# A change to a kernel

A Trainium2 kernel in raw Bass. Each change is traced through the code before it is run; then its result is given, and at the end why.

## The inputs

The reference program's inputs, by name, type and shape:

~~~text
L0_attn_hidden_states: float32 [2, 4096, 256]
L0_attn_Wq: float32 [256, 256]
L0_attn_Wk: float32 [256, 256]
L0_attn_Wv: float32 [256, 256]
L0_attn_Wo: float32 [256, 256]
L0_attn_norm_w: float32 [32]
L0_ffn_Wg: float32 [8, 256, 256]
L0_ffn_Wu: float32 [8, 256, 256]
L0_ffn_Wd: float32 [8, 256, 256]
L0_ffn_Wr: float32 [256, 8]
L0_ffn_temperature: float32 [1]
~~~

## The kernel

This version passes the check below. Parts that the changes do not touch are left out, as marked.

~~~python
import math
from contextlib import ExitStack
import concourse.bass as bass
from concourse import mybir
B, S, HID = 2, 4096, 256
H, D = 8, 32
E, INNER = 8, 256
P = 128
KT = HID // P
HG = H * D // P
HPG = H // HG
MT = INNER // P
ROWS = 256
BLOCKS = S // ROWS
TILES = B * ROWS // P
TOK = TILES * P
VA = D + 1
C = 64
PAIR = 2 * VA
LN_EPS = 1e-5
RMS_EPS = 1e-5
DENOM_EPS = 1.0
CENTER = 1.0 / math.e
LOWER = 0.5 - math.log(4.0 / 3.0)
UPPER = 0.5
TINY = 1e-8
STEPS = [
    [("xt", 0), ("xt", 1)],
    [],
    [("kv", 0), ("q", 0)],
    [],
    [("q", 1), ("kv", 1)],
    [("keep_x1",)],
    [("kt", 0), ("kt", 1)],
    [],
    [("su", 0), ("su", 1)],
    [],
    [("s", 0), ("s", 1)],
    [],
    [("o", 0), ("norm_stats", 0), ("o", 1)],
    [],
    [("norm_stats", 1)],
    [("norm_apply", 0)],
    [("ot", 0)],
    [("norm_apply", 1), ("carry",)],
    [("wo", 0), ("ot", 1)],
    [("ln2_stats", 0)],
    [("wo", 1), ("ln2_add", 0)],
    [("ln2_stats", 1)],
    [("ln3_stats", 0)],
    [("ln2_add", 1), ("ln3_stats", 1)],
    [("ln3_apply", 0)],
    [("ln3_norm", 1)],
    [("ft", 0), ("ft", 1), ("ft_out", 0), ("ft_out", 1)],
    [],
]
FIRST_PE = [("xt", 0), ("kv", 0), ("q", 0), ("xt", 1), ("su", 0), ("kv", 1), ("kt", 0), ("kt", 1), ("s", 0), ("q", 1), ("su", 1),
            ("o", 0), ("s", 1), ("o", 1), ("ot", 0), ("wo", 0), ("ot", 1), ("wo", 1), ("ft", 0), ("ft", 1)]
FIRST_ACT = [("high", "wkv"), ("xt", 0), ("high", "wq"), ("high", "wo"), ("unit", 0), ("unit", 1), ("kv", 0), ("q", 0), ("xt", 1),
             ("unit", 2), ("unit", 3), ("unit", 4), ("unit", 5), ("unit", 6), ("kv", 1), ("kt", 0), ("kt", 1), ("unit", 7),
             ("unit", 8), ("q", 1), ("unit", 9), ("unit", 10), ("o", 0), ("unit", 11), ("unit", 12), ("unit", 13), ("unit", 14),
             ("unit", 15), ("o", 1), ("unit", 16), ("ot", 0), ("unit", 17), ("unit", 18), ("unit", 19), ("wo", 0), ("ot", 1),
             ("unit", 20), ("unit", 21), ("wo", 1), ("unit", 22), ("unit", 23), ("ft_out", 0), ("ft_out", 1)]
FIRST_DVE = [("x_stats", 0), ("x_norm", 0), ("low", "wkv"), ("xt", 0), ("x_stats", 1), ("scale", "wo"), ("low", "wq"),
             ("x_norm", 1), ("low", "wo"), ("xt", 1), ("unit", 0), ("su", 0), ("unit", 1), ("unit", 2), ("unit", 3), ("unit", 4),
             ("unit", 5), ("unit", 6), ("s", 0), ("unit", 7), ("unit", 8), ("su", 1), ("unit", 9), ("norm_stats", 0), ("s", 1),
             ("unit", 10), ("unit", 11), ("unit", 12), ("unit", 13), ("norm_apply", 0), ("norm_stats", 1), ("unit", 14),
             ("ot", 0), ("unit", 15), ("unit", 16), ("unit", 17), ("norm_apply", 1), ("ln2_stats", 0), ("ot", 1), ("ln2_add", 0),
             ("ln3_stats", 0), ("ln2_stats", 1), ("unit", 18), ("ln2_add", 1), ("ln3_stats", 1), ("ln3_norm", 0), ("unit", 19),
             ("ln3_norm", 1), ("ft_out", 0), ("ft_out", 1), ("unit", 20), ("unit", 21)]
FIRST_POOL = [("x_stats", 0), ("x_stats", 1), ("norm_stats", 0), ("norm_stats", 1), ("carry", 0), ("ln2_stats", 0), ("ln2_stats", 1),
              ("ln3_stats", 0), ("ln3_stats", 1)]
FIRST_WARM = {("kv", 0): 6, ("s", 1): 2, ("o", 1): 5, ("ot", 0): 5, ("wo", 0): 6, ("ot", 1): 3, ("wo", 1): 6, ("ft", 0): 20}
ROUTER, ROUTER_T = ("r",), ("rt",)
def psum_steps(steps):
    return [s for after in steps for s in after
            if s[0] in ("xt", "q", "kv", "kt", "s", "o", "su", "ot", "wo", "ft")] + [ROUTER, ROUTER_T]
PSUM_STEPS, FIRST_PSUM_STEPS = psum_steps(STEPS), FIRST_PE + [ROUTER, ROUTER_T]
N_PSUM = len(PSUM_STEPS)
def build_program(nc, x, wq_t, wkv_t, wo_t, norm_w, wg, wu, wd, wr, temperature, out):
    f32, f32r = mybir.dt.float32, mybir.dt.float32r
    ALU, ACT, AX = mybir.AluOpType, mybir.ActivationFunctionType, mybir.AxisListType
    ctx = ExitStack()
    with ctx:
        def sb(name, shape, dt=f32):
            return ctx.enter_context(nc.sbuf_tensor(name, shape, dt))
        def sem(name):
            return ctx.enter_context(nc.semaphore(name))
        w_hi = sb("w_hi", [P, 3 * E, 2, 256], f32r)
        w_lo = sb("w_lo", [P, 3 * E, 2, 256], f32r)
        wq_hi, wq_lo = sb("wq_hi", [P, KT, HID], f32r), sb("wq_lo", [P, KT, HID], f32r)
        wkv_hi, wkv_lo = sb("wkv_hi", [P, KT, 2 * HID], f32r), sb("wkv_lo", [P, KT, 2 * HID], f32r)
        wo_hi, wo_lo = sb("wo_hi", [P, HG, HID], f32r), sb("wo_lo", [P, HG, HID], f32r)
        wr_pad = sb("wr_pad", [P, KT, D])
        nw = sb("nw", [P, HG])
        temp = sb("temp", [P, 1])
        half_inv_t = sb("half_inv_t", [P, 1])
        xs = sb("xs", [P, TILES, HID])
        rows = sb("rows", [P, TILES, HID])
        xt_hi, xt_lo = sb("xt_hi", [P, KT, TOK], f32r), sb("xt_lo", [P, KT, TOK], f32r)
        q_t = sb("q_t", [P, HG, TOK])
        k_sb = sb("k_sb", [P, TILES, H * D])
        v_sb = sb("v_sb", [P, TILES, H, VA])
        kz = sb("kz", [P, 2, HG, 2, 2 * P])
        shared = sb("shared", [P, TILES * HID])
        probs = [flat.rearrange("p (r b n c) -> p r b n c", r=2, b=2, c=C)
                 for flat in (rows[:, :, :].rearrange("p t n -> p (t n)"), shared[:, :])]
        o_n = shared[:, :].rearrange("p (a b h d) -> p a b h d", a=2, b=2, h=H)
        fin = shared[:, :].rearrange("p (t n) -> p t n", t=TILES)
        state = sb("state", [P, 5, B, HG, PAIR])
        o_sb0 = sb("o_sb0", [P, 2, H, VA])
        o_sq = sb("o_sq", [P, 2, H, VA])
        ot_hi, ot_lo = ([xt[:, p, :].rearrange("p (b n) -> p b n", b=B) for p in range(2)] for xt in (xt_hi, xt_lo))
        x1 = sb("x1", [P, TILES, HID])
        o_sb = [o_sb0[:, :, :, :], x1[:, :, :].rearrange("p t n -> p (t n)")[:, 0:2 * H * VA]
                .rearrange("p (b h v) -> p b h v", b=2, h=H)]
        ft_hi, ft_lo = sb("ft_hi", [P, KT, TOK], f32r), sb("ft_lo", [P, KT, TOK], f32r)
        h_hi, h_lo = sb("h_hi", [P, 2, MT, TOK], f32r), sb("h_lo", [P, 2, MT, TOK], f32r)
        late = sb("late", [P, 3072])
        h_f = late[:, 0:1024].rearrange("p (m n) -> p m n", m=MT)
        acc = late[:, 1024:2048].rearrange("p (t n) -> p t n", t=TILES)
        x1_kept = late[:, 2048:3072].rearrange("p (t n) -> p t n", t=TILES)
        bn1, bn2, bn3, bn4 = (sb(f"bn{n}", [P, TILES, 6]) for n in (1, 2, 3, 4))
        mv1, mv2, mv3, mv4 = (sb(f"mv{n}", [P, TILES, 2]) for n in (1, 2, 3, 4))
        var1, var2, var3, var4 = (sb(f"var{n}", [P, TILES]) for n in (1, 2, 3, 4))
        rstd1, rstd2, rstd3, rstd4 = (sb(f"rstd{n}", [P, TILES]) for n in (1, 2, 3, 4))
        shift1, shift3, shift4 = (sb(f"shift{n}", [P, TILES]) for n in (1, 3, 4))
        den2, ssq = sb("den2", [P, 2, H]), sb("ssq", [P, 2, H])
        rms_f = rms_in = sb("rms_in", [P, 2, 2, H])
        ident = sb("ident", [P, P])
        causal = sb("causal", [P, 1, C])
        odd_even = sb("odd_even", [P, 2])
        before = sb("before", [P, 1, E, E])
        minus_half, minus_one = sb("minus_half", [P, 2, H]), sb("minus_one", [P, TILES])
        ln_eps = sb("ln_eps", [P, TILES])
        euler = sb("euler", [P, TILES, E])
        inh = tanh = sb("tanh", [P, TILES, E])
        off, neg_off, dist, zone, below = (sb(n, [P, TILES, E]) for n in ("off", "neg_off", "dist", "zone", "below"))
        fallback, rank = (sb(n, [P, TILES, E]) for n in ("fallback", "rank"))
        expo = cube = off
        nearer, as_near = sb("nearer", [P, TILES, E, E]), sb("as_near", [P, TILES, E, E])
        diag = as_near[:, :, :, :].rearrange("p t a b -> p (t a b)")[:, 0:HPG * VA].rearrange("p (j v) -> p j v", j=HPG)
        rz = nearer[:, :, :, :].rearrange("p t a b -> p (t a b)")[:, 0:P]
        kinds = sb("kinds", [P, 2, TILES, E])
        sums, guarded, chosen = (sb(n, [P, 2, TILES]) for n in ("sums", "guarded", "chosen"))
        route = sb("route", [P, TILES, E])
        def bank(name):
            return ctx.enter_context(nc.psum_tensor(name, [P, 512], f32))
        gate_ps = bank("gate_ps")
        up_ps = [bank(f"up_ps{m}") for m in range(MT)]
        down_ps = bank("down_ps")
        att_ps = ctx.enter_context(nc.psum_tensor("att_ps", [P, 4, 512], f32))
        def counter(name, per_block, before_first=0):
            return sem(name), per_block, before_first
        x_loaded = counter("x_loaded", 32)
        out_stored = counter("out_stored", 32, 32)
        att_done = counter("att_done", N_PSUM)
        xn_ready = counter("xn_ready", TILES)
        xt_hi_ready = counter("xt_hi_ready", KT)
        xt_ready = counter("xt_ready", KT)
        q_ready = counter("q_ready", HG)
        k_ready = counter("k_ready", 2)
        v_ready = counter("v_ready", 2)
        kz_ready = counter("kz_ready", 2)
        prob_ready = counter("prob_ready", 2)
        o_own_done = counter("o_own_done", 2)
        o_copied = counter("o_copied", 2)
        o_squared = counter("o_squared", 2)
        rms_in_ready = counter("rms_in_ready", 2)
        rms_ready = counter("rms_ready", 2)
        on_ready = counter("on_ready", 2)
        state_ready = counter("state_ready", 2)
        state_carried = counter("state_carried", 1)
        ot_hi_ready = counter("ot_hi_ready", 2)
        ot_ready = counter("ot_ready", 2)
        wo_copied = counter("wo_copied", 2)
        centred = counter("centred", 2)
        x1_ready = counter("x1_ready", 2)
        x1n_ready = counter("x1n_ready", 2)
        last_out_ready = sem("last_out_ready")
        fin_ready = counter("fin_ready", 2)
        x1_copied = counter("x1_copied", 1)
        ft_hi_ready = counter("ft_hi_ready", 2)
        ft_ready = counter("ft_ready", 2)
        moments_ready = [counter(f"moments{n}_ready", k) for n, k in ((1, 2), (2, 2), (3, 2), (4, 2))]
        rstd_ready = [counter(f"rstd{n}_ready", k) for n, k in ((1, 2), (2, 2), (3, 2), (4, 2))]
        rz_copied = counter("rz_copied", 1)
        tanh_ready = counter("tanh_ready", 1)
        dist_ready = counter("dist_ready", 1)
        fallback_ready = counter("fallback_ready", 1)
        rank_ready = counter("rank_ready", 1)
        route_ready = counter("route_ready", 1)
        gate_done = counter("gate_done", 2 * E)
        up_done = counter("up_done", 2 * E)
        silu_ready = counter("silu_ready", 2 * E)
        h_ready = counter("h_ready", 2 * E)
        h_hi_ready = counter("h_hi_ready", 2 * E)
        h_lo_ready = counter("h_lo_ready", 2 * E)
        down_done = counter("down_done", 2 * E)
        down_copied = counter("down_copied", 2)
        acc_scaled = counter("acc_scaled", 2)
        down_read = counter("down_read", 2 * (E - 1))
        out_ready = counter("out_ready", 2)
        att_w_loaded = [sem(f"att_w_loaded{n}") for n in range(3)]
        small_loaded = sem("small_loaded")
        x_first = [sem(f"x_first{p}") for p in range(2)]
        stage_loaded = [sem(f"stage_loaded{n}") for n in range(8)]
        w_hi_ready = sem("w_hi_ready")
        w_ready = sem("w_ready")
        wo_scaled = sem("wo_scaled")
        wr_ready = sem("wr_ready")
        temp_ready = sem("temp_ready")
        const_ready = sem("const_ready")
        quarters_begun = sem("quarters_begun")
        dve_own, pool_own = sem("dve_own"), sem("pool_own")
        def reach(eng, count, block, k):
            s, per_block, first = count
            base, offset = block
            value = offset * per_block + k + first
            if isinstance(base, int):
                if base * per_block + value > first:
                    eng.wait_ge(s, base * per_block + value)
            else:
                eng.wait_ge(s, base * per_block + value)
        READ_OUT = {ROUTER: (rz_copied, 1), ROUTER_T: (tanh_ready, 1)}
        for n in range(KT):
            READ_OUT["xt", n] = (xt_ready, n + 1)
        for n in range(HG):
            READ_OUT["q", n] = (q_ready, n + 1)
        for p in range(2):
            READ_OUT["kv", p] = (v_ready, p + 1)
            READ_OUT["kt", p] = (kz_ready, p + 1)
            READ_OUT["s", p] = (prob_ready, p + 1)
            READ_OUT["o", p] = (o_copied, p + 1)
            READ_OUT["su", p] = (state_ready, p + 1)
            READ_OUT["ot", p] = (ot_ready, p + 1)
            READ_OUT["wo", p] = (wo_copied, p + 1)
            READ_OUT["ft", p] = (ft_ready, p + 1)
        def psum_order(a):
            return FIRST_PSUM_STEPS if isinstance(a[0], int) and a[0] + a[1] == 0 else PSUM_STEPS
        def number_of(step, a):
            return psum_order(a).index(step)
        def att_half(step, a):
            n = number_of(step, a) % 2
            columns = {"q": 512, "kv": 512, "s": 512, "su": B * HG * PAIR, "o": B * HPG * VA}.get(step[0], 256)
            if step[0] == "q" and not is_first(a):
                return att_ps[:, 2 * n, :]
            return att_ps[:, 2 * n:2 * n + 2, 0:256 if is_first(a) and step[0] == "q" else columns]
        def is_first(a):
            return psum_order(a) is FIRST_PSUM_STEPS
        def prob_of(p, a):
            return probs[1 - p if is_first(a) else p]
        def is_last(f):
            return isinstance(f[0], int) and sum(f) == BLOCKS - 1
        def down_banks(f):
            return [down_ps[:, :]] + ([att_ps[:, n, :] for n in range(4)] if is_last(f) else [])
        def down_bank(e, p, f):
            banks = down_banks(f)
            return banks[(2 * e + p) % len(banks)]
        def down_is_read(eng, d, f):
            if d < 2:
                reach(eng, down_copied, f, d + 1)
            else:
                reach(eng, down_read, f, d - 1)
        UNITS = 3 * E
        def unit_src(u):
            return (wg, wu, wd)[u % 3][u // 3, :, :].rearrange("(k p) n -> p k n", p=P)
        STAGES = [4, 5, 6, 7, 1, 2, 0, 3] * 2 + [4, 5, 0, 1, 2, 3, 4, 5]
        def unit_raw(u):
            n = STAGES[u]
            flat = late[:, 512 * n:512 * n + 512] if n < 6 else x1[:, 2 * n - 12:2 * n - 10, :].rearrange("p t n -> p (t n)")
            return flat.rearrange("p (k n) -> p k n", k=2)
        def unit_loads(u):
            return 16 * STAGES[:u + 1].count(STAGES[u])
        def stage_free(u):
            earlier = [v for v in range(u) if STAGES[v] == STAGES[u]]
            return ATT_W + earlier[-1] + 1 if earlier else {1: 1, 2: 1, 0: 2, 3: 3}.get(STAGES[u], 0)
        wq_raw = late[:, 0:512].rearrange("p (k n) -> p k n", k=KT)
        wkv_raw = late[:, 512:1536].rearrange("p (k n) -> p k n", k=KT)
        wo_raw = late[:, 1536:2048].rearrange("p (k n) -> p k n", k=HG)
        ATT_W = 3
        def rows_of(dram, b, row):
            return dram[b, bass.ds(row, ROWS), :].rearrange("(c p) n -> p c n", p=P)
        def halves(ap):
            return ap.rearrange("p (a n) -> p a n", a=2)
        def tiles_of(tensor, b):
            return tensor[:, b:TILES:B, :]
        def out_add(engine, eng, p, f):
            ts = slice(2 * p, 2 * p + 2)
            reach(eng, x1_copied, f, 1)
            reach(eng, fin_ready, f, p + 1)
            engine.tensor_tensor(x1_kept[:, ts, :], x1_kept[:, ts, :], fin[:, ts, :], ALU.add).then_inc(out_ready[0], 1)
# ... lines 293 to 295 left out
            def load_x(row):
                for b in range(B):
                    sp.dma_start(tiles_of(xs, b), rows_of(x, b, row)).then_inc(x_loaded[0], 16)
            def store_out(block, row, last=False):
                for p in range(2):
                    if last and p == 1:
                        sp.wait_ge(last_out_ready, 1)
                    else:
                        reach(sp, out_ready, block, p + 1)
                    sp.dma_start(out[:, bass.ds(row + p * P, P), :].rearrange("b p n -> p b n"),
                                 x1_kept[:, 2 * p:2 * p + 2, :]).then_inc(out_stored[0], 16)
            def load_first(p):
                sp.dma_start(xs[:, 2 * p:2 * p + 2, :], x[:, p * P:p * P + P, :].rearrange("b p n -> p b n"))\
                    .then_inc(x_first[p], 16)
# ... lines 310 to 333 left out
        def _(pe):
            def products(dst, pairs, before_low=None):
                terms = [(lhs, r_hi) for lhs_parts, (r_hi, _) in pairs for lhs in lhs_parts]
                low_terms = [(l_hi, r_lo) for (l_hi, _), (_, r_lo) in pairs]
                for n, (lhs, rhs) in enumerate(terms + low_terms):
                    if n == len(terms) and before_low:
                        before_low()
                    last = nc.tensor.matmul(dst, lhs, rhs, start=n == 0, stop=n == len(terms + low_terms) - 1)
                return last
            def with_state(p, dst, b, x, i):
                half, tok, c = slice(64 * x, 64 * x + 64), (2 * p + b) * P + C * i, b * HPG * VA + x * PAIR
                for g in range(HG):
                    last = nc.tensor.matmul(dst[C * g:C * g + C, i, c:c + PAIR], q_t[half, g, tok:tok + C],
                                            state[half, 2 * p + i, b, g, :], start=b == 0 and x == i, stop=b == B - 1 and x != i)
                return last
# ... lines 349 to 361 left out
            def o_other(p, dst, a):
                reach(pe, o_own_done, a, p + 1)
                pe.sem_inc(quarters_begun, 1)
                for b in range(B):
                    for x in range(2):
                        last = with_state(p, dst, b, x, 1 - x)
                return last
            def warm(count):
                for _ in range(count):
                    nc.tensor.matmul(gate_ps[:, 0:P], ident[:, :], ident[:, :], start=True, stop=True)
            def att_step(step, a):
                if step not in PSUM_STEPS:
                    return
                kind, dst, number = step[0], att_half(step, a), number_of(step, a)
                if number >= 2:
                    count, k = READ_OUT[psum_order(a)[number - 2]]
# ... lines 378 to 381 left out
                if kind == "xt":
                    if is_first(a):
                        p = step[1]
                        pe.wait_ge(xn_ready[0], 2 * p + 2)
                        for k in range(KT):
                            for t in range(2):
                                last = nc.tensor.transpose(dst[:, k, t * P:t * P + P], rows[:, 2 * p + t, k * P:k * P + P],
                                                           ident[:, :])
                    else:
                        k = step[1]
                        reach(pe, xn_ready, a, TILES)
                        for t in range(TILES):
                            last = nc.tensor.transpose(dst[:, t // 2, t % 2 * P:t % 2 * P + P],
                                                       rows[:, t, k * P:k * P + P], ident[:, :])
                elif kind == "q":
                    def q_products(out_ap, g, c):
                        return products(out_ap, [((wq_hi[:, k, g * P:g * P + P], wq_lo[:, k, g * P:g * P + P]),
                                                  (xt_hi[:, k, c], xt_lo[:, k, c])) for k in range(KT)])
                    if is_first(a):
                        p = step[1]
# ... lines 402 to 404 left out
                    else:
                        reach(pe, xt_ready, a, KT)
                        last = q_products(dst, step[1], slice(0, TOK))
                elif kind == "kv":
                    p = step[1]
                    reach(pe, xt_ready, a, p + 1 if is_first(a) else KT)
                    for b in range(B):
                        t = slice((2 * p + b) * P, (2 * p + b) * P + P)
                        last = products(dst[:, b, :], [((xt_hi[:, k, t], xt_lo[:, k, t]), (wkv_hi[:, k, :], wkv_lo[:, k, :]))
                                                       for k in range(KT)])
                elif kind == "kt":
                    p = step[1]
# ... lines 417 to 421 left out
                elif kind == "s":
                    p = step[1]
                    reach(pe, q_ready, a, p + 1 if is_first(a) else HG)
                    reach(pe, kz_ready, a, p + 1)
                    pe.sem_inc(quarters_begun, 1)
                    for b in range(B):
                        for n in range(2 * HG):
                            g, j = divmod(n, 2)
                            for i in range(2):
                                for r in range(2):
                                    half, c = slice(64 * r, 64 * r + 64), b * P + C * i
                                    tok = 2 * p * P + c
                                    last = nc.tensor.matmul(dst[C * i:C * i + C, r, (4 * b + n) * C:(4 * b + n) * C + C],
                                                            kz[half, p, g, j, c:c + C], q_t[half, g, tok:tok + C],
                                                            start=True, stop=True)
                elif kind == "o":
                    p = step[1]
                    reach(pe, prob_ready, a, p + 1)
                    reach(pe, v_ready, a, p + 1)
                    reach(pe, state_ready, a, p + 1)
                    pe.sem_inc(quarters_begun, 1)
                    o_own(p, dst, a).then_inc(o_own_done[0], 1)
                    if is_first(a):
                        warm(1)
                        last = o_other(p, dst, a)
                    elif p == 0:
                        return
                    else:
                        o_other(0, att_half(("o", 0), a), a).then_inc(att_done[0], 1)
                        last = o_other(1, dst, a)
                elif kind == "su":
                    p = step[1]
                    if psum_order(a)[number - 2][0] != "kv":
                        reach(pe, v_ready, a, p + 1)
                    pe.sem_inc(quarters_begun, 1)
                    for b in range(B):
                        for g in range(HG):
                            for x in range(2):
                                for i in range(2):
                                    chunk, c, out_c = slice(C * i, C * i + C), g * P + 64 * x, (b * HG + g) * PAIR
                                    h = g * HPG + 2 * x
                                    last = nc.tensor.matmul(dst[64 * x:64 * x + 64, i, out_c:out_c + PAIR],
                                                            k_sb[chunk, 2 * p + b, c:c + 64], v_sb[chunk, 2 * p + b, h:h + 2, :],
                                                            start=True, stop=True)
                elif kind == "ot":
                    p = step[1]
                    reach(pe, on_ready, a, p + 1)
                    for b in range(B):
                        by_group = dst[:, b, :].rearrange("p (g i c) -> p i g c", g=HG, i=2)
                        for i in range(2):
                            last = nc.tensor.transpose(by_group[:, i, :, :], o_n[:, p, b, i * HPG:i * HPG + HPG, :], ident[:, :])
                elif kind == "wo":
                    p = step[1]
                    reach(pe, ot_ready, a, p + 1)
                    for b in range(B):
                        last = products(dst[:, b, :],
                                        [((ot_hi[p][:, b, g * P:g * P + P], ot_lo[p][:, b, g * P:g * P + P]),
                                          (wo_hi[:, g, :], wo_lo[:, g, :])) for g in range(HG)])
                elif kind == "ft":
                    p = step[1]
                    reach(pe, x1n_ready, a, p + 1 if is_first(a) else 2)
                    for k in range(KT):
                        for t in range(2):
                            last = nc.tensor.transpose(dst[:, k, t * P:t * P + P], rows[:, 2 * p + t, k * P:k * P + P], ident[:, :])
                elif kind == "r":
                    reach(pe, ft_ready, a, 2)
                    for n, (k, part) in enumerate((k, part) for k in range(KT) for part in (ft_hi, ft_lo)):
                        for t in range(TILES):
                            last = nc.tensor.matmul(dst[D * t:D * t + D, 0, 0:P], wr_pad[:, k, :],
                                                    part[:, k, t * P:t * P + P].bitcast(f32), start=n == 0, stop=n == 2 * KT - 1)
                elif kind == "rt":
                    reach(pe, rz_copied, a, 1)
                    last = nc.tensor.transpose(dst[:, 0, 0:P], rz, ident[:, :])
                last.then_inc(att_done[0], 1)
            def up(e, m, f):
                c = slice(m * P, m * P + P)
                def into(dst, n):
                    return products(dst[:, :], [((w_hi[:, 3 * e + n, k, c], w_lo[:, 3 * e + n, k, c]),
                                                 (ft_hi[:, k, :], ft_lo[:, k, :])) for k in range(KT)],
                                    before_low=lambda: reach(pe, ft_ready, f, 2))
                reach(pe, ft_hi_ready, f, 2)
                reach(pe, silu_ready, f, 2 * e + m)
                into(gate_ps, 0).then_inc(gate_done[0], 1)
                reach(pe, h_ready, f, 2 * e + m - 1)
                into(up_ps[m], 1).then_inc(up_done[0], 1)
            def down(e, p, f):
                reach(pe, h_lo_ready, f, 2 * e + 2)
                earlier = 2 * e + p - len(down_banks(f))
                if earlier >= 0:
                    down_is_read(pe, earlier, f)
                elif earlier == -len(down_banks(f)):
                    reach(pe, down_read, f, 0)
                else:
                    reach(pe, rz_copied, f, 1)
                dst = down_bank(e, p, f)
                for t in range(2):
                    c = slice((2 * p + t) * P, (2 * p + t) * P + P)
                    last = products(dst[:, t * HID:t * HID + HID],
                                    [((h_hi[:, e % 2, m, c], h_lo[:, e % 2, m, c]),
                                      (w_hi[:, 3 * e + 2, m, :], w_lo[:, 3 * e + 2, m, :])) for m in range(MT)])
                last.then_inc(down_done[0], 1)
            def attention(n, a):
                for step in STEPS[n]:
                    att_step(step, a)
            def first_expert(a, f):
                attention(0, a)
                for m in range(MT):
                    up(1, m, f)
                    if m > 0:
                        attention(2 * m, a)
                    down(0, m, f)
                    attention(2 * m + 1, a)
            def rest(a, f):
                for e in range(2, E):
                    for m in range(MT):
                        up(e, m, f)
                        attention(4 * e - 4 + 2 * m, a)
                        down(e - 1, m, f)
                        attention(4 * e - 3 + 2 * m, a)
                up(0, 0, a)
                att_step(ROUTER, a)
                down(E - 1, 0, f)
                att_step(ROUTER_T, a)
                up(0, 1, a)
                down(E - 1, 1, f)
            pe.wait_ge(const_ready, 1)
            warm(14)
            for step in FIRST_PE:
                warm(FIRST_WARM.get(step, 0))
                if step == ("kv", 0):
                    pe.wait_ge(w_ready, 1)
                if step == ("q", 0):
                    pe.wait_ge(w_ready, 2)
                if step == ("wo", 0):
                    pe.wait_ge(w_ready, ATT_W)
                att_step(step, (0, 0))
# ... lines 558 to 575 left out
                    down(e - 1, 0, f)
                up(e, 1, f)
                if e == E - 1:
                    down(e - 1, 0, f)
                down(e - 1, 1, f)
            down(E - 1, 0, f)
            down(E - 1, 1, f)
        @block_scope.scalar
        def _(act):
            def copy(dst, src):
                return nc.scalar.activation(dst, src, ACT.Copy)
            def ln_apply(n, k, a, dst, src, tiles, shift, rstd):
                reach(act, rstd_ready[n - 1], a, k)
                for t in tiles:
                    last = nc.scalar.activation(dst[:, t, :], src[:, t, :], ACT.Identity, bias=shift[:, t:t + 1],
                                                scale=rstd[:, t:t + 1])
                return last
            def normalise_x(a):
                for t in range(TILES):
                    ln_apply(1, 2, a, rows, xs, [t], shift1, rstd1).then_inc(xn_ready[0], 1)
            def normalise_out(p, f):
                ln_apply(4, p + 1, f, fin, fin, range(2 * p, 2 * p + 2), shift4, rstd4).then_inc(fin_ready[0], 1)
            def att_step(step, a):
                kind = step[0]
                if step in PSUM_STEPS and kind not in ("s", "su", "ft"):
                    reach(act, att_done, a, number_of(step, a) + 1)
                    src = att_half(step, a)
                half = slice(2 * P * step[1], 2 * P * step[1] + 2 * P) if len(step) > 1 else None
                if kind == "xt":
                    copy(xt_hi[:, :, half] if is_first(a) else halves(xt_hi[:, step[1], :]), src).then_inc(xt_hi_ready[0], 1)
                elif kind == "q":
                    copy(q_t[:, :, half] if is_first(a) else q_t[:, step[1], :], src).then_inc(q_ready[0], 1)
                elif kind == "kv":
                    ts = slice(2 * step[1], 2 * step[1] + 2)
                    copy(k_sb[:, ts, :], src[:, :, 0:HID]).then_inc(k_ready[0], 1)
                    copy(v_sb[:, ts, :, 0:D], src[:, :, HID:2 * HID].rearrange("p b (h d) -> p b h d", h=H))\
                        .then_inc(v_ready[0], 1)
                elif kind == "kt":
                    for j in range(2):
                        last = nc.scalar.activation(kz[:, step[1], :, j, :], src, ACT.Copy, scale=odd_even[:, j:j + 1])
                    last.then_inc(kz_ready[0], 1)
                elif kind == "o":
                    p = step[1]
                    reach(act, on_ready, a, p - 1)
                    if is_first(a) and p == 1:
                        act.wait_ge(w_ready, ATT_W + 12)
                    for i in range(2):
                        last = copy(o_sb[p][:, :, i * HPG:i * HPG + HPG, :],
                                    src[:, i, :].rearrange("p (b j v) -> p b j v", b=B, j=HPG))
                    last.then_inc(o_copied[0], 1)
                    reach(act, rms_in_ready, a, p)
                    reach(act, o_copied, a, p + 1)
                    nc.scalar.activation(o_sq[:, :, :, :], o_sb[p], ACT.Square).then_inc(o_squared[0], 1)
                elif kind == "ot":
                    copy(ot_hi[step[1]], src).then_inc(ot_hi_ready[0], 1)
                elif kind == "wo":
                    p = step[1]
                    copy(rows[:, 2 * p:2 * p + 2, :], src)\
                        .then_inc(wo_copied[0], 1)
                elif kind == "ft_out":
                    p = step[1]
                    reach(act, att_done, a, number_of(("ft", p), a) + 1)
                    reach(act, up_done, a, 0)
                    copy(ft_hi[:, :, p * 2 * P:(p + 1) * 2 * P], att_half(("ft", p), a))\
                        .then_inc(ft_hi_ready[0], 1)
                elif kind == "ln3_apply":
                    p = step[1]
                    ln_apply(3, p + 1, a, rows, x1, range(2 * p, 2 * p + 2), shift3, rstd3).then_inc(x1n_ready[0], 1)
                elif kind == "r":
                    reach(act, rank_ready, a, 0)
                    copy(rz, src[:, 0, 0:P]).then_inc(rz_copied[0], 1)
            def router_tanh(a):
                reach(act, att_done, a, number_of(ROUTER_T, a) + 1)
                reach(act, fallback_ready, a, 0)
                logit = att_half(ROUTER_T, a)[:, 0, 0:P].rearrange("p (t e) -> p t e", t=TILES)[:, :, 0:E]
                nc.scalar.activation(tanh[:, :, :], logit, ACT.Tanh, scale=half_inv_t[:, 0:1]).then_inc(tanh_ready[0], 1)
            def keep_x1(f):
                reach(act, x1_ready, f, 2)
                reach(act, out_stored, f, 0)
                copy(x1_kept[:, :, :], x1[:, :, :]).then_inc(x1_copied[0], 1)
            def silu(e, m, f):
                reach(act, gate_done, f, 2 * e + m + 1)
                reach(act, h_lo_ready, f, 2 * e + m - 1)
                nc.scalar.activation(h_f[:, m, :], gate_ps[:, :], ACT.Silu).then_inc(silu_ready[0], 1)
            def copy_down(p, f):
                reach(act, down_read, f, 0)
                reach(act, down_done, f, p + 1)
                copy(acc[:, 2 * p:2 * p + 2, :], halves(down_bank(0, p, f))).then_inc(down_copied[0], 1)
            def high(e, m, f):
                reach(act, h_ready, f, 2 * e + m + 1)
                reach(act, down_done, f, 2 * e - 2)
                copy(h_hi[:, e % 2, m, :], h_f[:, m, :]).then_inc(h_hi_ready[0], 1)
            def attention(n, a, f=None):
                for step in STEPS[n]:
                    if step[0] == "keep_x1":
                        if f is not None:
                            keep_x1(f)
                    else:
                        att_step(step, a)
            def high_of_unit(u):
                act.wait_ge(stage_loaded[STAGES[u]], unit_loads(u))
                copy(w_hi[:, u, :, :], unit_raw(u)).then_inc(w_hi_ready, 1)
            def first_expert(a, f, done):
                if a is not None:
                    attention(0, a, f)
                silu(1, 0, f)
                high(1, 0, f)
                copy_down(0, f)
                if a is not None:
                    attention(1, a, f)
                silu(1, 1, f)
                high(1, 1, f)
                if a is not None:
                    attention(2, a, f)
                if done is not None:
                    normalise_out(0, done)
                copy_down(1, f)
                if a is not None:
                    attention(3, a, f)
                if done is not None:
                    normalise_out(1, done)
            def rest(a, f, more=True):
                for e in range(2, E):
                    for m in range(MT):
                        silu(e, m, f)
                        attention(4 * e - 4 + 2 * m, a, f)
                        high(e, m, f)
                        attention(4 * e - 3 + 2 * m, a, f)
                silu(0, 0, a)
                att_step(ROUTER, a)
                high(0, 0, a)
# ... lines 707 to 711 left out
            for step in FIRST_ACT:
                if step == ("high", "wkv"):
                    act.wait_ge(att_w_loaded[1], 16)
                    copy(wkv_hi[:, :, :], wkv_raw).then_inc(w_hi_ready, 1)
                elif step == ("high", "wq"):
                    act.wait_ge(att_w_loaded[0], 16)
                    copy(wq_hi[:, :, :], wq_raw).then_inc(w_hi_ready, 1)
                elif step == ("high", "wo"):
                    act.wait_ge(wo_scaled, 1)
                    copy(wo_hi[:, :, :], wo_raw).then_inc(w_hi_ready, 1)
                elif step[0] == "unit":
                    high_of_unit(step[1])
                else:
                    att_step(step, (0, 0))
            act.wait_ge(temp_ready, 1)
            act.wait_ge(w_ready, ATT_W + 20)
            silu(0, 0, (0, 0))
            att_step(ROUTER, (0, 0))
# ... lines 730 to 733 left out
            high(0, 1, (0, 0))
            act.wait_ge(w_ready, ATT_W + 22)
            first_expert((1, 0), (0, 0), None)
            with act.Fori(1, BLOCKS - 1) as i:
                rest((i, 0), (i, -1))
                first_expert((i, 1), (i, 0), (i, -1))
# ... lines 740 to 752 left out
        def _(dve):
            def settle(ins):
                ins.then_inc(dve_own, 1)
                dve.wait_ge(dve_own, 1).then_inc(dve_own, -1)
            def low(dst, src, high_part):
                return nc.vector.tensor_tensor(dst, src, high_part.bitcast(f32), ALU.subtract)
            def ln_stats(n, src, tiles, bn, mv, count=1):
                for t in tiles:
                    last = nc.vector.bn_stats(bn[:, t, :], src[:, t, :])
                settle(last)
                for t in tiles:
                    last = nc.vector.bn_aggr(mv[:, t, :], bn[:, t, :])
                last.then_inc(moments_ready[n - 1][0], count)
            def x_stats(a):
                reach(dve, x_loaded, a, 32)
                ln_stats(1, xs, range(TILES), bn1, mv1, 2)
            def normalise(n, p, dst, src, mv, rstd):
                dve.wait_ge(rstd_ready[n - 1][0], p + 1)
                for t in range(2 * p, 2 * p + 2):
                    last = nc.vector.tensor_scalar(dst[:, t, :], src[:, t, :], mv[:, t, 0:1], rstd[:, t:t + 1],
                                                   ALU.subtract, ALU.mult)
                return last
            def att_step(step, a):
                kind = step[0]
                if kind == "xt":
# ... lines 778 to 780 left out
                    reach(dve, xt_hi_ready, a, k + 1)
                    low(lo, att_half(step, a), hi).then_inc(xt_ready[0], 1)
                elif kind == "s":
                    reach(dve, att_done, a, number_of(step, a) + 1)
                    each = [P, 2, 4 * HG, C]
                    nc.vector.tensor_tensor(prob_of(step[1], a).rearrange("p r b n c -> p r (b n) c"),
                                            att_half(step, a).rearrange("p r (n c) -> p r n c", c=C),
                                            causal[:, :, :].unsqueeze(1).broadcast_to(each), ALU.mult)\
                        .then_inc(prob_ready[0], 1)
                elif kind == "su":
# ... lines 791 to 794 left out
                    for i in range(2):
                        added = att_half(step, a)[:, i, :].rearrange("p (n y v) -> p n y v", n=B * HG, y=2)
                        for y in range(2):
                            before_i, after_i = (state[:, m, :, :, y * VA:(y + 1) * VA]
# ... lines 799 to 817 left out
                elif kind == "ot":
                    p = step[1]
                    reach(dve, ot_hi_ready, a, p + 1)
                    low(ot_lo[p], att_half(step, a), ot_hi[p]).then_inc(ot_ready[0], 1)
                elif kind == "ln2_stats":
                    p = step[1]
                    reach(dve, wo_copied, a, p + 1)
                    ln_stats(2, rows, range(2 * p, 2 * p + 2), bn2, mv2)
                    reach(dve, moments_ready[1], a, p + 1)
                    for t in range(2 * p, 2 * p + 2):
                        last = nc.vector.tensor_scalar(rows[:, t, :], rows[:, t, :], mv2[:, t, 0:1], None, ALU.subtract)
                    last.then_inc(centred[0], 1)
                elif kind == "ln2_add":
# ... lines 831 to 834 left out
                    for t in range(2 * p, 2 * p + 2):
                        last = nc.vector.scalar_tensor_tensor(x1[:, t, :], rows[:, t, :], rstd2[:, t:t + 1], xs[:, t, :],
                                                              ALU.mult, ALU.add)
                    last.then_inc(x1_ready[0], 1)
# ... lines 839 to 842 left out
                elif kind == "ln3_norm":
# ... lines 844 to 846 left out
                    for t in range(2 * p, 2 * p + 2):
                        last = nc.vector.tensor_scalar(rows[:, t, :], x1[:, t, :], mv3[:, t, 0:1], rstd3[:, t:t + 1],
                                                       ALU.subtract, ALU.mult)
                    last.then_inc(x1n_ready[0], 1)
                elif kind == "ft_out":
                    p = step[1]
                    c = slice(p * 2 * P, (p + 1) * 2 * P)
                    reach(dve, ft_hi_ready, a, p + 1)
                    low(ft_lo[:, :, c], att_half(("ft", p), a), ft_hi[:, :, c])\
                        .then_inc(ft_ready[0], 1)
            def hidden(e, m, f):
                reach(dve, silu_ready, f, 2 * e + m + 1)
                reach(dve, up_done, f, 2 * e + m + 1)
                nc.vector.tensor_tensor(h_f[:, m, :], h_f[:, m, :], up_ps[m][:, :], ALU.mult).then_inc(h_ready[0], 1)
            def low_hidden(e, m, f):
                reach(dve, h_hi_ready, f, 2 * e + m + 1)
                low(h_lo[:, e % 2, m, :], h_f[:, m, :], h_hi[:, e % 2, m, :]).then_inc(h_lo_ready[0], 1)
            def scale_first(p, f):
                reach(dve, route_ready, f, 1)
                reach(dve, down_copied, f, p + 1)
                for t in range(2 * p, 2 * p + 2):
                    last = nc.vector.tensor_scalar(acc[:, t, :], acc[:, t, :], route[:, t, 0:1], None, ALU.mult)
                last.then_inc(acc_scaled[0], 1)
            def add_down(e, p, f):
                if e == 1:
                    reach(dve, acc_scaled, f, p + 1)
                if e == E - 1 and is_last(f):
                    reach(dve, down_read, f, 2 * (e - 2) + p + 1)
                reach(dve, down_done, f, 2 * e + p + 1)
                for n in range(2):
                    t, src = 2 * p + n, down_bank(e, p, f)[:, n * HID:(n + 1) * HID]
                    dst = fin if e == E - 1 else acc
                    last = nc.vector.scalar_tensor_tensor(dst[:, t, :], src, route[:, t, e:e + 1], acc[:, t, :],
                                                          ALU.mult, ALU.add)
                last.then_inc(down_read[0], 1)
            def out_stats(p, f):
                reach(dve, down_read, f, 2 * (E - 2) + p + 1)
                ln_stats(4, fin, range(2 * p, 2 * p + 2), bn4, mv4)
            def route_rank(a):
                shape = [P, TILES, E, E]
                mine, other = (dist[:, :, :].unsqueeze(n).broadcast_to(shape) for n in (3, 2))
                reach(dve, dist_ready, a, 1)
                nc.vector.tensor_tensor(nearer[:, :, :, :], other, mine, ALU.is_lt)
                settle(nc.vector.tensor_tensor(as_near[:, :, :, :], other, mine, ALU.is_equal))
                settle(nc.vector.tensor_tensor(as_near[:, :, :, :], as_near[:, :, :, :],
                                               before[:, :, :, :].broadcast_to(shape), ALU.mult))
                settle(nc.vector.tensor_tensor(nearer[:, :, :, :], nearer[:, :, :, :], as_near[:, :, :, :], ALU.add))
                nc.vector.tensor_reduce(rank[:, :, :], nearer[:, :, :, :], AX.X, ALU.add).then_inc(rank_ready[0], 1)
# ... lines 895 to 912 left out
            def attention(n, a):
                for step in STEPS[n]:
                    att_step(step, a)
            def low_of_unit(u):
                dve.wait_ge(w_hi_ready, ATT_W + u + 1)
                low(w_lo[:, u, :, :], unit_raw(u), w_hi[:, u, :, :]).then_inc(w_ready, 1)
# ... lines 919 to 958 left out
            for step in FIRST_DVE:
# ... lines 960 to 963 left out
                elif kind == "x_norm":
                    normalise(1, p, rows, xs, mv1, rstd1).then_inc(xn_ready[0], 2)
                elif step == ("low", "wkv"):
                    dve.wait_ge(w_hi_ready, 1)
                    low(wkv_lo[:, :, :], wkv_raw, wkv_hi[:, :, :]).then_inc(w_ready, 1)
                elif step == ("low", "wq"):
                    dve.wait_ge(w_hi_ready, 2)
                    low(wq_lo[:, :, :], wq_raw, wq_hi[:, :, :]).then_inc(w_ready, 1)
                elif step == ("scale", "wo"):
                    dve.wait_ge(small_loaded, 48)
                    dve.wait_ge(att_w_loaded[2], 16)
# ... lines 975 to 978 left out
                    nc.vector.tensor_scalar(half_inv_t[:, :], half_inv_t[:, :], 0.5, None, ALU.mult).then_inc(temp_ready, 1)
                elif step == ("low", "wo"):
                    dve.wait_ge(w_hi_ready, 3)
                    low(wo_lo[:, :, :], wo_raw, wo_hi[:, :, :]).then_inc(w_ready, 1)
                elif kind == "unit":
                    low_of_unit(p)
                else:
# ... lines 986 to 1024 left out
            def settle(ins):
                ins.then_inc(pool_own, 1)
                pool.wait_ge(pool_own, 1).then_inc(pool_own, -1)
            def inverse_root(n, k, tiles, a, mv, var, rstd, shift, count=1):
                reach(pool, moments_ready[n - 1], a, k)
                nc.gpsimd.tensor_tensor(shift[:, tiles], mv[:, tiles, 0], minus_one[:, tiles], ALU.mult)
                settle(nc.gpsimd.tensor_scalar(var[:, tiles], mv[:, tiles, 1], LN_EPS, None, ALU.add))
                settle(nc.gpsimd.tensor_tensor(rstd[:, tiles], var[:, tiles], minus_half[:, 0, tiles], ALU.pow))
                nc.gpsimd.tensor_tensor(shift[:, tiles], shift[:, tiles], rstd[:, tiles], ALU.mult)\
                    .then_inc(rstd_ready[n - 1][0], count)
            def root_only(n, p, a, mv, var, rstd):
                ts = slice(2 * p, 2 * p + 2)
                reach(pool, moments_ready[n - 1], a, p + 1)
                settle(nc.gpsimd.tensor_tensor(var[:, ts], mv[:, ts, 1], ln_eps[:, ts], ALU.add))
                nc.gpsimd.tensor_tensor(rstd[:, ts], var[:, ts], minus_half[:, 0, ts], ALU.pow).then_inc(rstd_ready[n - 1][0], 1)
            def x_root(a):
                inverse_root(1, 2, slice(0, TILES), a, mv1, var1, rstd1, shift1, 2)
            def out_root(f):
                for p in range(2):
                    inverse_root(4, p + 1, slice(2 * p, 2 * p + 2), f, mv4, var4, rstd4, shift4)
# ... lines 1045 to 1084 left out
            def attention(n, a):
                for step in STEPS[n]:
                    att_step(step, a)
# ... lines 1088 to 1133 left out
def kernel(L0_attn_hidden_states, L0_attn_Wq, L0_attn_Wk, L0_attn_Wv, L0_attn_Wo, L0_attn_norm_w,
# ... lines 1135 to 1139 left out
    layouts = {
# ... lines 1141 to 1144 left out
        "norm_w": np.tile(L0_attn_norm_w, H).reshape(HG, P).T,
# ... lines 1146 to 1153 left out
    for name, a in layouts.items():
        a = np.ascontiguousarray(a)
        arrays[f"in_{name}"] = a
        args.append(nc.dram_tensor(f"in_{name}", a.shape, _mybir.dt.from_np(a.dtype), kind="ExternalInput").ap())
    args.append(nc.dram_tensor("out_rows", (B, S, HID), _mybir.dt.float32, kind="ExternalOutput").ap())
# ... lines 1159 to 1162 left out
~~~

## The check

Each version is built for the chip and then run in the instruction-level simulator with its race detector on. The run must end, and the outputs must be finite and agree with the reference within bounds. A version can fail by a data race, a semaphore race, a deadlock, NaN or inf, wrong values, a read of memory that it has not written, or a refusal by the build. The simulator fills memory that was never written with NaN and refuses most reads of bytes that still belong to an earlier tile.

## Change 1, to the kernel above

~~~diff
--- before.py
+++ after.py
@@ -52,7 +52,7 @@
     [("ln3_apply", 0)],
     [("ln3_norm", 1)],
     [("ft", 0), ("ft", 1), ("ft_out", 0), ("ft_out", 1)],
-    [],
+    [("ft_whole",)],
 ]
 FIRST_PE = [("xt", 0), ("kv", 0), ("q", 0), ("xt", 1), ("su", 0), ("kv", 1), ("kt", 0), ("kt", 1), ("s", 0), ("q", 1), ("su", 1),
             ("o", 0), ("s", 1), ("o", 1), ("ot", 0), ("wo", 0), ("ot", 1), ("wo", 1), ("ft", 0), ("ft", 1)]
@@ -60,7 +60,7 @@
              ("unit", 2), ("unit", 3), ("unit", 4), ("unit", 5), ("unit", 6), ("kv", 1), ("kt", 0), ("kt", 1), ("unit", 7),
              ("unit", 8), ("q", 1), ("unit", 9), ("unit", 10), ("o", 0), ("unit", 11), ("unit", 12), ("unit", 13), ("unit", 14),
              ("unit", 15), ("o", 1), ("unit", 16), ("ot", 0), ("unit", 17), ("unit", 18), ("unit", 19), ("wo", 0), ("ot", 1),
-             ("unit", 20), ("unit", 21), ("wo", 1), ("unit", 22), ("unit", 23), ("ft_out", 0), ("ft_out", 1)]
+             ("unit", 20), ("unit", 21), ("wo", 1), ("unit", 22), ("unit", 23), ("ft_out", 0), ("ft_out", 1), ("ft_whole",)]
 FIRST_DVE = [("x_stats", 0), ("x_norm", 0), ("low", "wkv"), ("xt", 0), ("x_stats", 1), ("scale", "wo"), ("low", "wq"),
              ("x_norm", 1), ("low", "wo"), ("xt", 1), ("unit", 0), ("su", 0), ("unit", 1), ("unit", 2), ("unit", 3), ("unit", 4),
              ("unit", 5), ("unit", 6), ("s", 0), ("unit", 7), ("unit", 8), ("su", 1), ("unit", 9), ("norm_stats", 0), ("s", 1),
@@ -114,6 +114,7 @@
         x1 = sb("x1", [P, TILES, HID])
         o_sb = [o_sb0[:, :, :, :], x1[:, :, :].rearrange("p t n -> p (t n)")[:, 0:2 * H * VA]
                 .rearrange("p (b h v) -> p b h v", b=2, h=H)]
+        ft_whole = rows[:, :, :].rearrange("p t n -> p (t n)").rearrange("p (k n) -> p k n", k=KT)
         ft_hi, ft_lo = sb("ft_hi", [P, KT, TOK], f32r), sb("ft_lo", [P, KT, TOK], f32r)
         h_hi, h_lo = sb("h_hi", [P, 2, MT, TOK], f32r), sb("h_lo", [P, 2, MT, TOK], f32r)
         late = sb("late", [P, 3072])
@@ -182,6 +183,7 @@
         x1_copied = counter("x1_copied", 1)
         ft_hi_ready = counter("ft_hi_ready", 2)
         ft_ready = counter("ft_ready", 2)
+        ft_whole_ready = counter("ft_whole_ready", 1)
         moments_ready = [counter(f"moments{n}_ready", k) for n, k in ((1, 2), (2, 2), (3, 2), (4, 2))]
         rstd_ready = [counter(f"rstd{n}_ready", k) for n, k in ((1, 2), (2, 2), (3, 2), (4, 2))]
         rz_copied = counter("rz_copied", 1)
@@ -484,11 +486,11 @@
                         for t in range(2):
                             last = nc.tensor.transpose(dst[:, k, t * P:t * P + P], rows[:, 2 * p + t, k * P:k * P + P], ident[:, :])
                 elif kind == "r":
-                    reach(pe, ft_ready, a, 2)
-                    for n, (k, part) in enumerate((k, part) for k in range(KT) for part in (ft_hi, ft_lo)):
+                    reach(pe, ft_whole_ready, a, 1)
+                    for k in range(KT):
                         for t in range(TILES):
                             last = nc.tensor.matmul(dst[D * t:D * t + D, 0, 0:P], wr_pad[:, k, :],
-                                                    part[:, k, t * P:t * P + P].bitcast(f32), start=n == 0, stop=n == 2 * KT - 1)
+                                                    ft_whole[:, k, t * P:t * P + P], start=k == 0, stop=k == KT - 1)
                 elif kind == "rt":
                     reach(pe, rz_copied, a, 1)
                     last = nc.tensor.transpose(dst[:, 0, 0:P], rz, ident[:, :])
@@ -638,6 +640,11 @@
                     reach(act, up_done, a, 0)
                     copy(ft_hi[:, :, p * 2 * P:(p + 1) * 2 * P], att_half(("ft", p), a))\
                         .then_inc(ft_hi_ready[0], 1)
+                elif kind == "ft_whole":
+                    for p in range(2):
+                        reach(act, ft_ready, a, p + 1)
+                        last = copy(ft_whole[:, :, p * 2 * P:(p + 1) * 2 * P], att_half(("ft", p), a))
+                    last.then_inc(ft_whole_ready[0], 1)
                 elif kind == "ln3_apply":
                     p = step[1]
                     ln_apply(3, p + 1, a, rows, x1, range(2 * p, 2 * p + 2), shift3, rstd3).then_inc(x1n_ready[0], 1)
~~~

### Trace

1. The diff in order.
- STEPS[27] goes from empty to `("ft_whole",)`.
- FIRST_ACT gains the same step after `("ft_out", 1)`.
- `ft_whole` is a new f32 view of `rows`, [128, 2, 512].
- `ft_whole_ready` is a new counter, 1 per block.
- PE step "r" waits on `ft_whole_ready` in place of `ft_ready`, and runs 2 × 4 matmuls on `ft_whole` in place of 4 × 4 on ft_hi/ft_lo.
- The ACT `att_step` gains a branch copying the two ft PSUM halves into `ft_whole`.

2. Does the new step name upset a list? `psum_steps` keeps only named kinds, and "ft_whole" is not among them, so N_PSUM stays at 20 + 2 = 22 and both orders keep ft 0 at 18, ft 1 at 19, r at 20, rt at 21. On PE, `if step not in PSUM_STEPS: return` drops it. On ACT, `half` is None for a one-element tuple and the new branch does not use it. FIRST_ACT reaches `att_step(step, (0, 0))` through the final else. The DVE and Pool `att_step` bodies are partly left out; both already walk a one-element step in the same lists, `("keep_x1",)`.

3. Is STEPS[27] visited exactly once per block? There are 28 entries. `rest` gives 4e-4+2m: e=2, m=0 gives 4 and 5; e=4, m=1 gives 14 and 15; e=7, m=1 gives 26 and 27. `first_expert` takes 0 to 3. So ACT increments once per block: 1 after the first block, i+1 for a=(i,0). PE's `reach(pe, ft_whole_ready, a, 1)` computes i·1+0+1 = i+1. The only increment is on ACT, in order, so no other increment can satisfy the wait.

4. Shapes. TILES = 2·256/128 = 4, TOK = 512; `rows` has 4·256 = 1024 elements per partition, split as 2 × 512. Each copy's destination `ft_whole[:, :, p*256:(p+1)*256]` is [128, 2, 256], and `att_half(("ft", p), a)` is `att_ps[:, 2n:2n+2, 0:256]`, also [128, 2, 256]. ACT may read PSUM and write f32 SBUF. The matmul operands `wr_pad` and `ft_whole` are both f32, K=128, moving width 128; no space is added.

5. Does ACT overwrite `rows` while PE still transposes from it? Copy p=0 covers flat 0:256 and 512:768, which are tiles 0 and 2. Tile 2 belongs to ft 1, so `reach(act, ft_ready, a, 1)` alone would not protect it. But ACT ran `("ft_out", 1)` earlier, and that waits `att_done` for number 19+1. TensorE matmuls complete in program order, as the Trainium skill's PSUM page states, so both ft transposes have finished reading. Both ft_out steps precede ft_whole in STEPS[26]/[27] and in FIRST_ACT. The question closes on that `att_done` wait.

6. Other accesses of `rows` near that point: DVE `ln3_norm` and ACT `ln3_apply` write it before `x1n_ready`, which PE awaits before ft; the chain PE to ACT orders these. In the steady order PE awaits `x1n_ready` 2 even for ft 0; in the first block ft 1 awaits 2. DVE's `ln2_add` reads rows ahead of those writes. `probs[0]` aliases rows, but its o products precede the wo copy into rows.

7. Who next writes `rows` while r may read it? `normalise_x` on ACT, for the following block. The call is in a left-out part. The ACT `first_expert` is printed whole and has none; `rest` is printed from its start through `att_step(ROUTER, a)` and `high(0, 0, a)` without one, and the first-block sequence also shows none before ROUTER. Lines 707 to 711 and 730 to 733 come after ROUTER in ACT order. The ROUTER branch first runs `reach(act, att_done, a, 21)`, and r's increment sits on its last matmul, k=1, t=3. Any later ACT write therefore follows all eight reads of `ft_whole`.

8. Can PE overwrite the ft halves before ACT's second reading? ft 0 is number 18, half 0; ft 1 is 19, half 1. r is 20, half 0, and its general release is only `ft_ready` 1, now too weak on its own, since ACT reads half 0 later. But r's own `reach(pe, ft_whole_ready, a, 1)` stands before its first matmul, and the increment is on copy p=1. ScalarE's queue is strict FIFO (Trainium skill, PSUM page), and kt likewise signals only on the second of two ACT writes. rt, in half 1, follows r on PE. Lines 378 to 381 are left out, but r's printed wait covers both halves. `down_banks` uses att_ps only for the last f, in the tail after that block's router.

9. Bank collision between ACT and DVE? DVE `low` reads half n and then raises `ft_ready` to p+1; ACT waits p+1 before reading that half. While ACT reads half 0, DVE may read half 1: banks 0-1 against 2-3. No shared bank × quadrant arises.

10. Does the new ACT wait close a cycle? In steady state ACT does ft_out 0, ft_out 1, high(7,1), ft_whole, then immediately silu(0,0,a). That silu awaits `gate_done` of `up(0, 0, a)`, whose `before_low` already awaits `ft_ready` 2. So ACT already depended on `ft_ready` 2 at that position, with no instruction in between. The left-out DVE order cannot require anything new of ACT. First block: DVE's ft_out 1 needs only `ft_hi_ready` 2, and the later waits on `temp_ready` and `w_ready` feed nothing into it; the highs for units 20 to 23 are issued on ACT before. r awaits a copy that awaits only DVE. No cycle is left.

11. Removed read and wait. r no longer reads ft_hi/ft_lo, so their next overwrite, guarded by `up_done` k=0, has fewer readers to wait for. The dropped `ft_ready` 2 is implied by `ft_whole_ready`, because ACT awaited it before copy p=1.

12. Values and flags. Old: Wr·hi + Wr·lo over k; new: Wr·(full transposed value) in f32, the same sum without the split's rounding. Column order: the ft transpose puts tile 2p+t at half column t·128 in plane k, so `ft_whole[:, k, 128·(2p+t) …]` holds tile 2p+t, matching `t * P`. Flags: for each t, start at k=0 and stop at k=1; the four open groups lie at partitions 0, 32, 64, 96 with M = D = 32, one quadrant each. The Trainium skill's PSUM page makes groups in different quadrants independent, so start at t=1 does not clear t=0.

13. Weighing. No fault is certain and none possible on the printed lines. The riskiest access is the ACT copy p=0 into tile 2 of `rows`, closed by ft_out 1's `reach(act, att_done, a, number_of(("ft", p), a) + 1)`; next is the reuse of `rows` by the following block, closed by ROUTER's `att_done` wait. A small doubt remains over the left-out lines. A pass is expected.

Verdict before the run: it passes the check (chance of passing: 91 in 100).

### Result

The version passed the check. It also gave the right result on a Trainium2 chip.

## Why change 1 passed

A near version failed with a data race:

~~~text
PsumBankConflict: PSUM bank conflict (core 0): Activation READ(att_ps) and the earlier DVE READ(att_ps) both use PSUM bank 4, partitions 0-31, and nothing orders them: the earlier instruction is DVE instruction #93 and engine Activation is only synchronized with DVE instructions through #92.
Prior Instruction I-3707 : DVE TensorTensor wait:S[ft_hi_ready]>=1 out=[dt.float32r@ft_lo_set:[[1024, 128], [512, 2], [1, 256]]] in=[dt.float32@att_ps_set:[[2048, 128], [512, 2], [1, 256]], dt.float32@ft_hi_set:[[1024, 128], [512, 2], [1, 256]]] op=AluOpType.subtract  update:S[ft_ready]++1
[cut]
~~~

From that version to this one:

~~~diff
--- before.py
+++ after.py
@@ -643,4 +643,5 @@
                 elif kind == "ft_whole":
                     for p in range(2):
+                        reach(act, ft_ready, a, p + 1)
                         last = copy(ft_whole[:, :, p * 2 * P:(p + 1) * 2 * P], att_half(("ft", p), a))
                     last.then_inc(ft_whole_ready[0], 1)
~~~

The riskiest spot is the second reading of the ft PSUM halves. ScalarE reads each half in `ft_out`, VectorE's `low(ft_lo[:, :, c], att_half(("ft", p), a), ft_hi[:, :, c])` reads it again, and the new `ft_whole` copy reads it a third time. Both engines must not read one bank × quadrant together; the Trainium skill's PSUM page counts read against read as a collision, and the message applies the same rule.

`reach(act, ft_ready, a, p + 1)` keeps it right: VectorE's `low` raises `ft_ready` on completion, so ScalarE copies half p only afterwards. Without that line, in the first block, where `ft_whole` follows `ft_out` 1 directly in `FIRST_ACT`, ScalarE's earlier waits cover only the ft transposes (`att_done`), not the `low`.

The near version lacks exactly that line. I-3707 waits `ft_hi_ready` >= 1, reads `att_ps`, writes `ft_lo` and updates `ft_ready`: likely the p = 0 `low` of the first block. ft 0 is number 18, so half 0, planes 0 and 1 of `att_ps`; with gate, two up and one down bank ahead, plane 0 is bank 4, as printed. The Activation read is not named; it is likely the p = 0 `ft_whole` copy.

The other ends hold too: step "r" waits on `ft_whole_ready` before it overwrites half 0, and `ft_out` 1's `att_done` wait precedes the overwrite of `rows`.

The trace in hindsight. Step 9 decided it: it paired VectorE's `low` with the new ScalarE copy and closed on the `ft_ready` p+1 wait, the line whose absence the near run reports. Its banks 0-1 and 2-3 count within `att_ps`; the message's bank 4 is plane 0 there. Step 13 ranked the `rows` overwrite as riskiest instead; that also closes, on `ft_out` 1's `att_done` wait of 20.

Steps 2, 7, 8 and 10 touched left-out lines (other engines' step bodies, the `normalise_x` call, the general PSUM release, the steady VectorE order). The pass settles that this program ends with right values in the simulator, and the chip run gave the right result too; it does not show those lines.

To carry over. When a change adds a second ScalarE read of a PSUM half that VectorE also reads, check that a semaphore raised by VectorE's read is awaited before the new read, since two reads of one bank and quadrant also conflict.
